# A change to a kernel

A Trainium2 kernel in Tile for eight cores. Each change is traced through the code before it is run; then its result is given, and at the end why.

## The inputs

The reference program's inputs, by name, type and shape, before any split over the cores:

~~~text
x: bfloat16 [8, 2048, 64]
adj: bfloat16 [2048, 2048]
L0_gnn_H: bfloat16 [2048, 64]
L0_gnn_W: bfloat16 [64, 64]
L0_gnn_W_ind: bfloat16 [64, 64]
L0_gnn_a_node: bfloat16 [64]
L0_gnn_a_gn: bfloat16 [64]
L0_gnn_a_ge: bfloat16 [64]
L0_gnn_fcW: bfloat16 [64, 128]
L0_gnn_fcb: bfloat16 [128]
L0_gnn_av: bfloat16 [128]
L1_gnn_W: bfloat16 [64, 64]
L1_gnn_a: bfloat16 [128, 1]
L2_gnn_intervention_value: bfloat16 [1, 64]
L2_gnn_W1: bfloat16 [64, 128]
L2_gnn_b1: bfloat16 [64]
L2_gnn_W2: bfloat16 [64, 64]
L2_gnn_b2: bfloat16 [64]
L3_gnn_embedding: bfloat16 [2048, 16]
L3_gnn_weight: bfloat16 [16, 3, 64, 64]
L3_gnn_bias: bfloat16 [16, 64]
~~~

## The kernel

This version passes the check below.

~~~python
import contextlib
import numpy as np
import ml_dtypes
import concourse.tile as tile
from concourse import mybir
F32 = mybir.dt.float32
BF = mybir.dt.bfloat16
I16 = mybir.dt.int16
I32 = mybir.dt.int32
A = mybir.AluOpType
AF = mybir.ActivationFunctionType
GROUP = [list(range(8))]
def input_shard_spec():
    return {"x": (("core_a", "core_b", "hbm"), None, None)}
def tpos(s):
    return (s % 2) * 8 + s // 2
def spos(t):
    return (t % 8) * 2 + t // 8
def col(ap):
    return ap.unsqueeze(1)
def bcast(ap, n):
    return ap.unsqueeze(2).to_broadcast([ap.shape[0], ap.shape[1], n])
def flat(ap):
    return ap.rearrange("p a b -> p (a b)")
def kernel(tc, ins, outs):
    nc = tc.nc
    V, S, P, T = nc.vector, nc.scalar, nc.gpsimd, nc.tensor
    cb = np.zeros((128, 5 * 128 + 1024), np.float32)
    cb[:, 0:128] = np.eye(128)
    cb[:, 128:256] = np.triu(np.ones((128, 128)), 1)
    cb[:, 256:384] = np.eye(128) - np.eye(128, k=-1)
    rst = np.ones(1024)
    rst[::64] = 0
    cb[:, 384:1408] = rst[None, :]
    cb[:, 1408:1536] = np.eye(128) - np.eye(128, k=1)
    cb[:, 1536:] = np.eye(128, k=1)
    cb_d = nc.inline_tensor(cb.astype(ml_dtypes.bfloat16), name="const_bf")
    ci = np.zeros((128, 1024), np.int16)
    ci[:, 0:512] = np.arange(512)[None, :]
    ci[:, 512:] = np.arange(512)[None, :] + 1
    ci_d = nc.inline_tensor(ci, name="const_i16")
    with contextlib.ExitStack() as ctx:
        M = ctx.enter_context(tc.sbuf_pool(name="main", bufs=1))
        def mt(shape, dt, name):
            return M.tile(list(shape), dt, name=name)
        x0 = mt([128, 8, 2, 64], BF, "x0")
        Hb = mt([128, 8, 2, 64], BF, "Hb")
        cbt = mt([128, 5 * 128 + 1024], BF, "cbt")
        cit = mt([128, 1024], I16, "cit")
        W0 = mt([64, 64], BF, "W0")
        vecs = mt([128, 8], BF, "vecs")
        V.memset(vecs[:], 0.0)
        xin = ins["x"][0].rearrange("(h q p) f -> h p q f", h=2, p=128)
        Hin = ins["L0_gnn_H"][:, :].rearrange("(h q p) e -> h p q e", h=2, p=128)
        nc.sync.dma_start(x0[:, :, 0, :], xin[0])
        nc.scalar.dma_start(x0[:, :, 1, :], xin[1])
        nc.sync.dma_start(Hb[:, :, 0, :], Hin[0])
        nc.scalar.dma_start(Hb[:, :, 1, :], Hin[1])
        nc.sync.dma_start(cbt[:], cb_d[:, :])
        nc.scalar.dma_start(W0[:], ins["L0_gnn_W"][:, :])
        nc.scalar.dma_start(vecs[0:64, 0:1], col(ins["L0_gnn_a_gn"][:]))
        nc.scalar.dma_start(vecs[0:64, 1:2], col(ins["L0_gnn_a_node"][:]))
        nc.sync.dma_start(cit[:], ci_d[:, :])
        x0s = x0[:].rearrange("p q h f -> p (q h) f")
        ident, tri, bdif, rstm = cbt[:, 0:128], cbt[:, 128:256], cbt[:, 256:384], cbt[:, 384:1408]
        dif, shf = cbt[:, 1408:1536], cbt[:, 1536:1664]
        iota_p, iota_pm = cit[:, 0:512], cit[:, 512:1024]
        BD0 = mt([128, 2, 130], BF, "BD0")
        BD1 = mt([128, 2, 65], BF, "BD1")
        ABC = mt([128, 2, 128], BF, "ABC")
        FC = mt([128, 2, 128], BF, "FC")
        W1g = mt([64, 64], BF, "W1g")
        WS = mt([128, 3, 8, 64], BF, "WS")
        W1B = mt([128, 2, 2, 64], BF, "W1B")
        W2B = mt([128, 2, 64], BF, "W2B")
        MB = mt([128, 2, 64], BF, "MB")
        BB = mt([128, 8, 64], BF, "BB")
        emb = mt([128, 16, 16], BF, "emb")
        embP = nc.dram_tensor("emb_by_dim", [16, 2, 8, 128], BF, kind="Internal")
        w1 = mt([64, 128], BF, "w1")
        w2 = mt([64, 64], BF, "w2")
        b1s = mt([128, 1], BF, "b1s")
        b2c = mt([64, 1], BF, "b2c")
        b2b = mt([128, 64], BF, "b2b")
        one_c = mt([128, 1], F32, "one_c")
        mone_c = mt([128, 1], F32, "mone_c")
        warm = mt([128, 1], F32, "warm")
        V.memset(one_c[:], 1.0)
        V.memset(mone_c[:], -1.0)
        S.activation(warm[:], mone_c[:], AF.Exp)
        for z in (BD0, BD1, ABC, FC, BB, W1B, W2B, MB):
            V.memset(z[:], 0.0)
        for h in range(2):
            hp = slice(64 * h, 64 * h + 64)
            nc.scalar.dma_start(BD0[hp, h, 0:64], ins["L0_gnn_W"][:, :])
            nc.scalar.dma_start(BD0[hp, h, 66:130], ins["L0_gnn_W_ind"][:, :])
        G_ = nc.gpsimd
        G_.dma_start(vecs[0:64, 2:3], col(ins["L0_gnn_a_ge"][:]))
        G_.dma_start(vecs[:, 3:4], col(ins["L0_gnn_av"][:]))
        G_.dma_start(vecs[:, 7:8], col(ins["L0_gnn_fcb"][:]))
        for h in range(2):
            G_.dma_start(FC[64 * h:64 * h + 64, h, :], ins["L0_gnn_fcW"][:, :])
        G_.dma_start(vecs[0:64, 5:6], ins["L1_gnn_a"][0:64, :])
        G_.dma_start(vecs[0:64, 6:7], ins["L1_gnn_a"][64:128, :])
        G_.dma_start(W1g[:], ins["L1_gnn_W"][:, :])
        for h in range(2):
            G_.dma_start(BD1[64 * h:64 * h + 64, h, 0:64], ins["L1_gnn_W"][:, :])
        G_.dma_start(w1[:], ins["L2_gnn_W1"][:, :])
        G_.dma_start(w2[:], ins["L2_gnn_W2"][:, :])
        for h in range(2):
            G_.dma_start(b1s[64 * h:64 * h + 64, :], col(ins["L2_gnn_b1"][:]))
        G_.dma_start(b2c[:], col(ins["L2_gnn_b2"][:]))
        G_.dma_start(b2b[:], ins["L2_gnn_b2"][:].unsqueeze(0).to_broadcast([128, 64]))
        G_.dma_start(emb[:], ins["L3_gnn_embedding"][:, :].rearrange("(p j) d -> p j d", j=16))
        Win = ins["L3_gnn_weight"]
        for k in range(3):
            for h in range(2):
                G_.dma_start(WS[64 * h:64 * h + 64, k], Win[:, k].rearrange("(e t) i o -> t i e o", t=2)[h])
        for s in range(8):
            G_.dma_start(BB[16 * s:16 * s + 16, s, :], ins["L3_gnn_bias"][:, :])
        adjT = mt([128, 16, 2048], BF, "adjT")
        for k in range(16):
            nc.sync.dma_start(adjT[:, k, :], ins["adj"][:, k * 128:(k + 1) * 128], transpose=True)
        SA = ctx.enter_context(tc.sbuf_pool(name="sharea", bufs=1))
        maskA = SA.tile([128, 8, 2048], BF, name="maskA", offset=0)
        EP = SA.tile([128, 8, 2048], BF, name="EP", offset=0)
        SH = ctx.enter_context(tc.sbuf_pool(name="share", bufs=1))
        CS = SH.tile([128, 16, 512], BF, name="CS", offset=0)
        ONT = SH.tile([128, 64, 128], BF, name="ONT", offset=16384)
        maskB = SH.tile([128, 8, 2048], BF, name="maskB", offset=0)
        def mask(k):
            return maskA[:, k, :] if k < 8 else maskB[:, k - 8, :]
        def emit_mask(k):
            V.tensor_scalar(mask(k), adjT[:, k, :], 0.5, None, A.is_gt)
        xa = mt([128, 16, 64], F32, "xa")
        hin = mt([128, 16, 64], BF, "hin")
        LNP = ctx.enter_context(tc.sbuf_pool(name="lnp", bufs=1))
        def layernorm(xs, c):
            st = LNP.tile([128, 8, 6], F32, name="ln_st")
            ms = LNP.tile([128, 8], F32, name="ln_ms")
            d = LNP.tile([128, 8], F32, name="ln_d")
            m2 = LNP.tile([128, 8], F32, name="ln_m2")
            nb = LNP.tile([128, 8], F32, name="ln_nb")
            yi = LNP.tile([128, 8], I32, name="ln_y")
            xc = LNP.tile([128, 5, 64], BF, name="ln_xc")
            b = 8 * c
            for s in range(8):
                V.bn_stats(st[:, s, :], xs[:, b + s, :])
            V.tensor_tensor(d[:], st[:, :, 1], st[:, :, 4], A.subtract)
            V.tensor_tensor(m2[:], st[:, :, 2], st[:, :, 5], A.add)
            V.scalar_tensor_tensor(d[:], d[:], 16.0, d[:], A.mult, A.mult)
            V.tensor_tensor(ms[:], st[:, :, 1], st[:, :, 4], A.add)
            V.scalar_tensor_tensor(d[:], d[:], 64e-5, m2[:], A.add, A.add)
            V.tensor_scalar(yi[:], d[:].bitcast(I32), 1, None, A.logical_shift_right)
            V.tensor_scalar(yi[:], yi[:], -1, 0x5F3759DF, A.mult, A.add)
            y = yi[:].bitcast(F32)
            for c0, c1 in ((-0.5, 1.5), (-4.0, 12.0)):
                V.tensor_tensor(m2[:], y, y, A.mult)
                V.scalar_tensor_tensor(m2[:], m2[:], c0, d[:], A.mult, A.mult)
                V.scalar_tensor_tensor(y, m2[:], c1, y, A.add, A.mult)
            V.scalar_tensor_tensor(nb[:], ms[:], -0.5, y, A.mult, A.mult)
            for s in range(5, 8):
                S.activation(hin[:, b + s, :], xs[:, b + s, :], AF.Relu, bias=nb[:, s:s + 1], scale=y[:, s:s + 1])
            for s in range(5):
                V.tensor_scalar(xc[:, s, :], xs[:, b + s, :], y[:, s:s + 1], nb[:, s:s + 1], A.mult, A.add)
            V.tensor_scalar(hin[:, b:b + 5, :], xc[:], 0.0, None, A.max)
        def transpose_hin(PS, dst, c):
            tp = PS.tile([128, 8, 128], BF, name="tr")
            for q in range(4 * c, 4 * c + 4):
                T.transpose(tp[:, q, :], flat(hin[:, 2 * q:2 * q + 2, :]), ident)
            cs = slice(4 * c, 4 * c + 4)
            (V.tensor_copy if c else S.copy)(dst[:, cs, :], tp[:, cs, :])
        with contextlib.ExitStack() as l0:
            L = l0.enter_context(tc.sbuf_pool(name="l0", bufs=1))
            LW = l0.enter_context(tc.sbuf_pool(name="l0w", bufs=3))
            PS = l0.enter_context(tc.psum_pool(name="ps0", bufs=1))
            def p_small(shape, dt=F32):
                return PS.tile(shape, dt, name="sm")
            def p_big():
                return PS.tile([128, 1024], F32, name="dp", bufs=2)
            nz = PS.tile([128, 512], F32, name="nz")
            layernorm(x0s, 0)
            wtp = p_small([64, 64], BF)
            T.transpose(wtp[:], W0[:], ident[0:64, 0:64])
            wt = L.tile([64, 2, 64], BF, name="wt")
            for d in range(2):
                S.copy(wt[:, d, :], wtp[:])
            fp = p_small([128, 2])
            T.matmul(fp[:], flat(wt[:]), vecs[0:64, 0:2], start=True, stop=True)
            for h in range(2):
                hp = slice(64 * h, 64 * h + 64)
                S.copy(BD0[hp, h, 64:66], fp[hp, 0:2])
            layernorm(x0s, 1)
            hT = L.tile([128, 8, 128], BF, name="hT")
            HN = L.tile([128, 16, 64], BF, name="HN")
            GN = L.tile([128, 16], BF, name="GN")
            HH = L.tile([128, 16, 64], BF, name="HH")
            GD = L.tile([128, 2, 16], BF, name="GD")
            WH = L.tile([128, 16, 65], BF, name="WH")
            XI = L.tile([128, 16, 65], BF, name="XI")
            sraw = L.tile([128, 16], F32, name="sraw")
            wnode = L.tile([128, 16], F32, name="wnode")
            PAIR = L.tile([128, 16, 2, 64], BF, name="PAIR")
            V.memset(XI[:, :, 64], 1.0)
            for u in range(4):
                if u % 2 == 0:
                    transpose_hin(PS, hT, u // 2)
                pp = p_big()
                for i in range(2):
                    T.matmul(pp[:, 512 * i:512 * i + 260], hT[:, 2 * u + i, :], flat(BD0[:]), start=True, stop=True)
                pv = pp[:].rearrange("p (i c) -> p i c", c=512)[:, :, 0:260].rearrange("p i (s c) -> p i s c", c=130)
                ss = slice(4 * u, 4 * u + 4)
                o4 = lambda ap: ap.rearrange("p (i s) c -> p i s c", s=2)
                S.copy(o4(HN[:, ss, :]), pv[:, :, :, 0:64])
                V.tensor_copy(GN[:, ss].rearrange("p (i s) -> p i s", s=2), pv[:, :, :, 64])
                V.tensor_copy(sraw[:, ss].rearrange("p (i s) -> p i s", s=2), pv[:, :, :, 65])
                S.copy(o4(XI[:, ss, 0:64]), pv[:, :, :, 66:130])
            V.scalar_tensor_tensor(sraw[:], sraw[:], 0.2, sraw[:], A.mult, A.max)
            S.activation(wnode[:], sraw[:], AF.Exp)
            V.tensor_tensor(WH[:, :, 0:64], HN[:], bcast(wnode[:], 64), A.mult)
            V.tensor_copy(WH[:, :, 64], wnode[:])
            Hm = L.tile([128, 16, 64], BF, name="Hm")
            OE = L.tile([128, 8, 512], BF, name="OE")
            cum = L.tile([128, 16, 64], BF, name="cum")
            Rk = L.tile([128, 16, 64], BF, name="Rk")
            cnt = L.tile([128, 16], BF, name="cnt")
            st0 = L.tile([128, 16], F32, name="st0")
            Rd = L.tile([128, 16, 64], BF, name="Rd")
            V.tensor_scalar(Hm[:], Hb[:].rearrange("p q h e -> p (q h) e"), 0.0, None, A.is_gt)
            for c in range(4):
                cs = slice(4 * c, 4 * c + 4)
                V.tensor_tensor_scan(flat(cum[:, cs, :]), rstm[:, 0:256], flat(Hm[:, cs, :]), 0.0, A.mult, A.add)
            V.tensor_copy(cnt[:], cum[:, :, 63])
            stp = p_small([128, 16])
            T.matmul(stp[:], tri, cnt[:], start=True, stop=True)
            V.tensor_copy(st0[:], stp[:])
            V.tensor_tensor(Rk[:], cum[:], Hm[:], A.mult)
            rdp = PS.tile([128, 1024], F32, name="dp", bufs=2)
            for c in range(2):
                T.matmul(rdp[:, 512 * c:512 * c + 512], dif, flat(Rk[:, 8 * c:8 * c + 8, :]), start=True, stop=False)
                T.matmul(rdp[:, 512 * c:512 * c + 512], shf, bcast(cnt[:, 8 * c:8 * c + 8], 64), start=False, stop=True)
            S.copy(flat(Rd[:]), rdp[:])
            vts = {}
            def started(q):
                for s in (2 * q, 2 * q + 1):
                    V.tensor_scalar(CS[:, s, :], iota_p, st0[:, s:s + 1], None, A.is_ge)
            def one_hot_nodes(q):
                for s in (2 * q, 2 * q + 1):
                    onp = PS.tile([128, 512], F32, name="tr")
                    for k in range(4):
                        kb = slice(128 * k, 128 * k + 128)
                        T.matmul(onp[:, kb], CS[:, s, kb], bdif, start=True, stop=True)
                    S.copy(flat(ONT[:, 4 * s:4 * s + 4, :]), onp[:])
            def one_hot_edges(q):
                oep = PS.tile([128, 512], F32, name="oe")
                for h in range(2):
                    s = 2 * q + h
                    T.matmul(oep[64 * h:64 * h + 64, :], Rd[:, s, :], CS[:, s, :], start=True, stop=True)
                V.tensor_tensor(OE[:, q, :], oep[:], iota_pm, A.is_equal)
            HL = Rk
            started(0)
            one_hot_edges(0)
            one_hot_nodes(0)
            started(1)
            started(2)
            hdp = p_big()
            gdp = p_small([128, 16])
            for c in range(2):
                T.matmul(hdp[:, 512 * c:512 * c + 512], dif, flat(HN[:, 8 * c:8 * c + 8, :]), start=True, stop=True)
            T.matmul(gdp[:], dif, GN[:], start=True, stop=True)
            S.copy(flat(HH[:]), hdp[:])
            V.tensor_copy(GD[:, 0], gdp[:])
            V.tensor_tensor(flat(HL[:]), hdp[:], flat(HH[:]), A.subtract)
            V.tensor_tensor(GD[:, 1], gdp[:], GD[:, 0], A.subtract)
            ap = p_small([128, 65])
            for s in range(16):
                for h in range(2):
                    T.matmul(ap[64 * h:64 * h + 64, :], Hm[:, s, :], WH[:, s, :], start=(s == 0), stop=(s == 15))
            one_hot_nodes(1)
            rden = L.tile([128, 1], F32, name="rden")
            agg = L.tile([128, 64], F32, name="agg")
            ah = L.tile([128, 128], BF, name="ah")
            mn = L.tile([128, 64], F32, name="mn0")
            V.reciprocal(rden[:], ap[:, 64:65])
            V.tensor_scalar(agg[:], ap[:, 0:64], rden[:], None, A.mult)
            V.tensor_copy(ah[:, 0:64], agg[:])
            V.tensor_scalar(mn[:], agg[:], 0.0, None, A.min)
            S.activation(mn[:], mn[:], AF.Exp)
            V.scalar_tensor_tensor(ah[:, 64:128], mn[:], -1.0, agg[:], A.add, A.max)
            tp2 = p_small([128, 64], BF)
            T.transpose(tp2[:], ah[0:64, :], ident[0:64, 0:64])
            ahT = L.tile([128, 2, 64], BF, name="ahT")
            for d in range(2):
                V.tensor_copy(ahT[:, d, :], tp2[:])
            fcb = L.tile([128, 1], F32, name="fcb")
            V.tensor_copy(fcb[:], vecs[:, 7:8])
            V.tensor_scalar(vecs[:, 4:5], vecs[:, 3:4], -1.0, None, A.mult)
            up = p_small([128, 128])
            T.matmul(up[:], FC[:, 1, :], flat(ahT[:]), start=True, stop=True)
            th = L.tile([128, 128], BF, name="th0")
            S.activation(th[:], up[:], AF.Tanh, bias=fcb[:])
            sp = p_small([128, 2])
            T.matmul(sp[:, 0:1], th[:], vecs[:, 3:4], start=True, stop=True)
            T.matmul(sp[:, 1:2], flat(ahT[:]), vecs[:, 2:3], start=True, stop=True)
            RE = L.tile([128, 2, 128], BF, name="RE")
            RS = L.tile([128, 2, 2], BF, name="RS")
            V.memset(RE[:], 0.0)
            V.memset(RS[:], 0.0)
            for h in range(2):
                hp = slice(64 * h, 64 * h + 64)
                V.tensor_scalar(RE[hp, h, 0:64], agg[hp, :], -1.0, None, A.mult)
                V.tensor_copy(RE[hp, h, 64:128], agg[hp, :])
                V.tensor_copy(RS[hp, h, 0:1], sp[hp, 1:2])
                S.activation(RS[hp, h, 1:2], sp[hp, 0:1], AF.Exp)
            P.tensor_tensor(WS[:, 0], WS[:, 0], WS[:, 2], A.subtract)
            P.tensor_tensor(WS[:, 2], WS[:, 2], WS[:, 2], A.add)
            rg = L.tile([128, 16], F32, name="rg")
            def pairs(u):
                zp = nz[:, 64 + 16 * u:80 + 16 * u].rearrange("p (j c) -> p j c", c=2)
                dpf = p_big()
                dp = dpf[:].rearrange("p (j c) -> p j c", c=128)
                for jj in range(8):
                    j = 8 * u + jj
                    s, k = j // 4, j % 4
                    kb = slice(128 * k, 128 * k + 128)
                    T.matmul(zp[:, jj, :], OE[:, s // 2, kb], RS[:, s % 2, :], start=True, stop=False)
                    T.matmul(zp[:, jj, 0:1], CS[:, s, kb], GD[:, 0, s:s + 1], start=False, stop=False)
                    T.matmul(zp[:, jj, 0:1], CS[:, s, kb], GD[:, 1, s:s + 1], start=False, stop=True)
                    T.matmul(dp[:, jj, :], OE[:, s // 2, kb], RE[:, s % 2, :], start=(jj % 4 == 0), stop=False, skip_group_check=True)
                    T.matmul(dp[:, jj, 0:64], CS[:, s, kb], HH[:, s, :], start=False, stop=False, skip_group_check=True)
                    T.matmul(dp[:, jj, 0:64], CS[:, s, kb], HL[:, s, :], start=False, stop=True, skip_group_check=True)
                beta = LW.tile([128, 8], F32, name="beta")
                ese = LW.tile([128, 8], BF, name="ese")
                S.activation(beta[:], zp[:, :, 0], AF.Tanh, scale=0.5)
                V.tensor_scalar(beta[:], beta[:], 0.5, 0.5, A.mult, A.add)
                V.tensor_copy(ese[:], zp[:, :, 1])
                qa = LW.tile([128, 8, 64], BF, name="qa")
                S.activation(qa[:], dp[:, :, 64:128], AF.Identity, bias=one_c[:])
                t1 = LW.tile([128, 8, 64], BF, name="t1")
                V.tensor_tensor(t1[:], dp[:, :, 0:64], bcast(beta[:], 64), A.mult)
                P.tensor_tensor(qa[:], qa[:], t1[:], A.add)
                V.tensor_scalar(t1[:], qa[:], 1.0, None, A.min)
                S.activation(t1[:], t1[:], AF.Exp, bias=mone_c[:])
                V.tensor_tensor(qa[:], qa[:], t1[:], A.max)
                Vt = LW.tile([128, 8, 65], BF, name="Vt")
                P.tensor_copy(Vt[:, :, 64], ese[:])
                P.tensor_tensor(Vt[:, :, 0:64], qa[:], bcast(ese[:], 64), A.mult)
                vts[u] = Vt
            def node_sums(u):
                gp = nz[:, 192 + 130 * (u % 2):322 + 130 * (u % 2)].rearrange("p (s c) -> p s c", c=65)
                for si in range(2):
                    s = 2 * u + si
                    for k in range(4):
                        T.matmul(gp[:, si, :], ONT[:, 4 * s + k, :], vts[u][:, 4 * si + k, :], start=(k == 0), stop=(k == 3))
                gs = slice(2 * u, 2 * u + 2)
                V.reciprocal(rg[:, gs], gp[:, :, 64])
                for si in range(2):
                    s = 2 * u + si
                    S.activation(PAIR[:, s, 1, :], gp[:, si, 0:64], AF.Identity, bias=mone_c[:], scale=rg[:, s:s + 1])
            eT2 = mt([128, 2, 128], BF, "eT2")
            II = mt([128, 64], BF, "II")
            b1a = mt([128, 1], F32, "b1a")
            b1b = mt([128, 1], F32, "b1b")
            rd = L.tile([128, 16], F32, name="rd")
            cg = L.tile([128, 16], F32, name="cg")
            df = WH[:, :, 0:64]
            xi = xa
            pst = {}
            def industry(g):
                ip = p_small([128, 4, 65])
                for si in range(4):
                    t = tpos(4 * g + si)
                    for k in range(16):
                        T.matmul(ip[:, si, :], adjT[:, k, t * 128:t * 128 + 128], XI[:, spos(k), :], start=(k == 0), stop=(k == 15))
                gs = slice(4 * g, 4 * g + 4)
                V.tensor_scalar(rd[:, gs], ip[:, :, 64], 1.0, None, A.max)
                V.reciprocal(rd[:, gs], rd[:, gs])
                V.tensor_tensor(PAIR[:, gs, 0, :], ip[:, :, 0:64], bcast(rd[:, gs], 64), A.mult)
                P.tensor_tensor(xi[:, gs, :], PAIR[:, gs, 0, :], x0s[:, gs, :], A.add)
            def attn_a(g):
                gs = slice(4 * g, 4 * g + 4)
                P.tensor_tensor(df[:, gs, :], PAIR[:, gs, 1, :], PAIR[:, gs, 0, :], A.subtract)
                tpp = PS.tile([128, 8, 128], BF, name="tr")
                for si in range(4):
                    T.transpose(tpp[:, si, :], PAIR[:, 4 * g + si].rearrange("p k f -> p (k f)"), ident)
                PT = LW.tile([128, 512], BF, name="PT", bufs=1)
                S.copy(PT[:].rearrange("p (s n) -> p s n", n=128), tpp[:, 0:4, :])
                pst[g] = PT
            def attn_b(g):
                PT = pst[g]
                thp = LW.tile([128, 2, 512], BF, name="thp", bufs=1)
                for k2 in range(2):
                    upp = PS.tile([128, 512], F32, name="oe")
                    T.matmul(upp[:], FC[:, k2, :], PT[:], start=True, stop=True)
                    S.activation(thp[:, k2, :], upp[:], AF.Tanh, bias=fcb[:])
                pst[g] = thp
            def attn_c(g):
                thp = pst[g]
                gs = slice(4 * g, 4 * g + 4)
                dps = nz[:, 460:464]
                for si in range(4):
                    T.matmul(dps[:, si:si + 1], thp[:, 1, 128 * si:128 * si + 128], vecs[:, 3:4], start=True, stop=False)
                    T.matmul(dps[:, si:si + 1], thp[:, 0, 128 * si:128 * si + 128], vecs[:, 4:5], start=False, stop=True)
                S.activation(cg[:, gs], dps, AF.Tanh, scale=0.5)
                V.tensor_scalar(cg[:, gs], cg[:, gs], 0.5, 0.5, A.mult, A.add)
                for s in range(4 * g, 4 * g + 4):
                    V.scalar_tensor_tensor(xa[:, s, :], df[:, s, :], cg[:, s:s + 1], xi[:, s, :], A.mult, A.add)
            def prepare():
                wtp = p_small([64, 64], BF)
                T.transpose(wtp[:], W1g[:], ident[0:64, 0:64])
                wt1 = L.tile([64, 2, 64], BF, name="wt1")
                for d in range(2):
                    V.tensor_copy(wt1[:, d, :], wtp[:])
                yield
                fp = p_small([128, 2])
                T.matmul(fp[:], flat(wt1[:]), vecs[0:64, 5:7], start=True, stop=True)
                for h in range(2):
                    hp = slice(64 * h, 64 * h + 64)
                    V.tensor_copy(BD1[hp, h, 64:65], fp[hp, 1:2])
                    V.tensor_copy(ABC[hp, h, :], fp[hp, 0:1].to_broadcast([64, 128]))
                yield
                w1d = L.tile([64, 2, 2, 64], BF, name="w1d")
                w2d = L.tile([64, 2, 64], BF, name="w2d")
                for d in range(2):
                    V.tensor_copy(w1d[:, :, d, :], w1[:].rearrange("o (k i) -> o k i", k=2))
                    V.tensor_copy(w2d[:, d, :], w2[:])
                tpa = p_small([128, 3, 64], BF)
                for k in range(2):
                    T.transpose(tpa[:, k, :], flat(w1d[:, k]), ident[0:64, 0:64])
                T.transpose(tpa[:, 2, :], flat(w2d[:]), ident[0:64, 0:64])
                yield
                for h in range(2):
                    hp = slice(64 * h, 64 * h + 64)
                    V.tensor_copy(W1B[hp, :, h, :], tpa[hp, 0:2, :])
                    V.tensor_copy(W2B[hp, h, :], tpa[hp, 2, :])
                yield
                mp = p_small([128, 65])
                T.matmul(mp[:, 0:64], flat(w2d[:]), W1B[0:64, 0, 0, :], start=True, stop=True)
                yield
                w1vd = L.tile([64, 2, 64], BF, name="w1vd")
                for d in range(2):
                    V.tensor_copy(w1vd[:, d, :], W1B[0:64, 0, 0, :])
                T.matmul(mp[:, 64:65], flat(w1vd[:]), b2c[:], start=True, stop=True)
                yield
                for h in range(2):
                    hp = slice(64 * h, 64 * h + 64)
                    V.tensor_copy(MB[hp, h, :], mp[hp, 0:64])
                V.tensor_copy(b1a[:], b1s[:])
                V.tensor_tensor(b1b[:], b1a[:], mp[:, 64:65], A.add)
                yield
                V.tensor_tensor(II[:], ident[:, 0:64], ident[:, 64:128], A.add)
                for g in range(2):
                    tpe = p_small([128, 128], BF)
                    T.transpose(tpe[:], flat(emb[:, 8 * g:8 * g + 8, :]), ident)
                    V.tensor_copy(eT2[:, g, :], tpe[:])
                    yield
                for j in range(8):
                    nc.sync.dma_start(embP[:, :, j, :], eT2[16 * j:16 * j + 16, :, :])
            prep = prepare()
            for u in range(13):
                if 0 <= u + 3 < 8:
                    started(u + 3)
                if 0 <= u + 1 < 8:
                    one_hot_edges(u + 1)
                if 0 <= u + 2 < 8:
                    one_hot_nodes(u + 2)
                if 0 <= u < 8:
                    pairs(u)
                if 3 <= u < 7:
                    industry(u - 3)
                if 2 <= u < 10:
                    node_sums(u - 2)
                for g, v in enumerate((5, 6, 8, 10)):
                    if u == v:
                        attn_a(g)
                    if u == v + 1:
                        attn_b(g)
                    if u == v + 2:
                        attn_c(g)
                        if g % 2 == 1:
                            layernorm(xa, g // 2)
                if u >= 0:
                    next(prep, None)
            for _ in prep:
                pass
            for k in range(8):
                emit_mask(k)
        with tc.sbuf_pool(name="l1", bufs=1) as L, tc.sbuf_pool(name="l1w", bufs=4) as LW:
            hT = L.tile([128, 8, 128], BF, name="hT1")
            Gb = L.tile([128, 2, 8, 128], BF, name="Gb")
            RP = L.tile([128, 16, 65], BF, name="RP")
            Kj = L.tile([128, 16], F32, name="Kj")
            F2 = L.tile([128, 16], F32, name="F2")
            with tc.psum_pool(name="psd", bufs=1) as PS:
                for c in range(2):
                    cs = slice(4 * c, 4 * c + 4)
                    ss = slice(8 * c, 8 * c + 8)
                    transpose_hin(PS, hT, c)
                    hr = PS.tile([128, 2, 512], F32, name=f"hr{c}")
                    for q in range(4):
                        T.matmul(hr[:, q // 2, 130 * (q % 2):130 * (q % 2) + 130], hT[:, 4 * c + q, :], flat(BD1[:]), start=True, stop=True)
                    hv = hr[:, :, 0:260].rearrange("p b (s c) -> p b s c", c=65)
                    b4 = lambda ap: ap.rearrange("p (b s) -> p b s", s=4)
                    S.activation(b4(Kj[:, ss]), hv[:, :, :, 64], AF.Exp, scale=0.8)
                    abp = PS.tile([128, 2, 512], F32, name="abp")
                    for h in range(2):
                        T.matmul(abp[:, h, :], ABC[:, h, :], flat(hT[:, cs, :]), start=True, stop=True)
                    S.activation(Gb[:, :, cs, :], abp[:].rearrange("p h (q n) -> p h q n", n=128), AF.Exp, scale=0.8)
                    S.activation(b4(F2[:, ss]), hv[:, :, :, 64], AF.Exp, scale=0.2)
                    V.tensor_copy(RP[:, ss, 64], F2[:, ss])
                    for b in range(2):
                        bs = slice(8 * c + 4 * b, 8 * c + 4 * b + 4)
                        V.tensor_tensor(RP[:, bs, 0:64], hv[:, b, :, 0:64], bcast(F2[:, bs], 64), A.mult)
            with tc.psum_pool(name="pse", bufs=1) as PS:
                op = PS.tile([128, 4, 512], F32, name="op")
                Gf = Gb[:].rearrange("p h q n -> p (h q n)")
                kinds = "DADPDADPADPADPAD"
                tiles = {}
                def weights(k):
                    s = spos(k)
                    kind = kinds[k]
                    if k >= 8:
                        emit_mask(k)
                    pt = LW.tile([128, 2048], BF, name="pp" if kind == "P" else "pt", bufs=2 if kind == "P" else 4)
                    if kind == "D":
                        V.tensor_scalar(pt[:], Gf, Kj[:, s:s + 1], 1.0, A.mult, A.max)
                    else:
                        S.activation(pt[:], Gf, AF.Relu, bias=mone_c[:], scale=Kj[:, s:s + 1])
                    (P if kind == "P" else V).tensor_tensor(pt[:], pt[:], mask(k), A.mult)
                    tiles[k] = pt
                order = []
                for k in range(16):
                    for kk in range(k, min(k + 4, 16)):
                        if kk not in order and (kk == k or kinds[kk] == "P"):
                            order.append(kk)
                            weights(kk)
                    pt = tiles[k]
                    for m in ([mask(k), pt[:]] if kinds[k] != "D" else [pt[:]]):
                        for so in range(16):
                            t = tpos(so)
                            b, c = so // 4, so % 4
                            T.matmul(op[:, b, 65 * c:65 * c + 65], m[:, 128 * t:128 * t + 128], RP[:, spos(k), :], start=(k == 0 and c == 0), stop=(k == 15), skip_group_check=True)
                rr = L.tile([128, 16], F32, name="rr")
                hp_ = L.tile([128, 16, 64], F32, name="hp_")
                ex = L.tile([128, 16, 64], F32, name="ex1")
                for b in range(4):
                    bs = slice(4 * b, 4 * b + 4)
                    ov = op[:, b, 0:260].rearrange("p (s c) -> p s c", c=65)
                    V.reciprocal(rr[:, bs], ov[:, :, 64])
                    V.tensor_tensor(hp_[:, bs, :], ov[:, :, 0:64], bcast(rr[:, bs], 64), A.mult)
                    S.activation(ex[:, bs, :], hp_[:, bs, :], AF.Exp)
                    V.scalar_tensor_tensor(xa[:, bs, :], hp_[:, bs, :], 0.0, xa[:, bs, :], A.max, A.add)
                    V.scalar_tensor_tensor(xa[:, bs, :], ex[:, bs, :], 1.0, xa[:, bs, :], A.min, A.add)
                    if b % 2 == 1:
                        layernorm(xa, b // 2)
        with tc.sbuf_pool(name="l2", bufs=1) as L, tc.sbuf_pool(name="l2w", bufs=2) as LW:
            for h in range(2):
                nc.sync.dma_start(EP[64 * h:64 * h + 64], embP[:].rearrange("(e t) g j p -> t e (g j p)", t=2)[h:h + 1].to_broadcast([64, 8, 2048]))
            nc.sync.dma_start(hin[0:1, 0, :], ins["L2_gnn_intervention_value"][:, :])
            vT = L.tile([128, 8, 128], BF, name="vT")
            b2m = L.tile([128, 64], F32, name="b2m")
            V.tensor_scalar(b2m[:], b2b[:], -1.0, None, A.add)
            bm16 = b2m[:].unsqueeze(1).to_broadcast([128, 16, 64])
            bb16 = b2b[:].unsqueeze(1).to_broadcast([128, 16, 64])
            with tc.psum_pool(name="psg", bufs=1) as PS:
                transpose_hin(PS, vT, 0)
                transpose_hin(PS, vT, 1)
                P.tensor_tensor(xa[:], xa[:], bm16, A.add)
                vcur, hprev = hin, flat(vT[:])
                for st in range(3):
                    vn = L.tile([128, 16, 64], BF, name=f"vn{st}")
                    hn = L.tile([128, 1024], BF, name=f"hn{st}")
                    for c in range(2):
                        cs = slice(512 * c, 512 * c + 512)
                        ep = PS.tile([128, 512], F32, name="ep", bufs=2)
                        for s in range(16):
                            k = tpos(s)
                            for h in range(2):
                                T.matmul(ep[64 * h:64 * h + 64, :], vcur[:, s, :], adjT[:, k, 1024 * h + 512 * c:1024 * h + 512 * c + 512], start=(s == 0), stop=(s == 15))
                        eb = LW.tile([128, 512], BF, name="eb")
                        V.tensor_copy(eb[:, 0:256], ep[:, 0:256])
                        S.copy(eb[:, 256:512], ep[:, 256:512])
                        hp2 = PS.tile([128, 512], F32, name="hp2", bufs=2)
                        T.matmul(hp2[:], flat(W1B[:, 0] if st == 0 else MB[:]), hprev[:, cs], start=True, stop=False)
                        T.matmul(hp2[:], flat(W1B[:, 1]), eb[:], start=False, stop=True)
                        bias = b1a if st == 0 else b1b
                        V.tensor_scalar(hn[:, 512 * c:512 * c + 256], hp2[:, 0:256], bias[:], 0.0, A.add, A.max)
                        S.activation(hn[:, 512 * c + 256:512 * c + 512], hp2[:, 256:512], AF.Relu, bias=bias[:])
                        vp = PS.tile([128, 8, 64], F32, name="vp", bufs=2)
                        for q in range(4):
                            T.matmul(flat(vp[:, 2 * q:2 * q + 2, :]), hn[:, 512 * c + 128 * q:512 * c + 128 * q + 128], flat(W2B[:]), start=True, stop=True)
                        for q in range(2):
                            so = slice(8 * c + 4 * q, 8 * c + 4 * q + 4)
                            if st < 2:
                                V.tensor_tensor(vn[:, so, :], vp[:, 4 * q:4 * q + 4, :], bb16[:, 0:4, :], A.add)
                            else:
                                V.tensor_tensor(xa[:, so, :], xa[:, so, :], vp[:, 4 * q:4 * q + 4, :], A.add)
                    vcur, hprev = vn, hn[:]
        with tc.sbuf_pool(name="l3", bufs=1) as L, tc.sbuf_pool(name="l3w", bufs=3) as LW:
            every = [L.tile([128, 8, 4, 64], BF, name=f"every{g}") for g in range(4)]
            mine = [L.tile([128, 4, 64], BF, name=f"mine{g}") for g in range(4)]
            HD = L.tile([128, 2, 16, 2, 64], BF, name="HD")
            XR = L.tile([128, 16, 2, 64], BF, name="XR")
            TD = SH.tile([128, 4, 16, 128], BF, name="TD", offset=0)
            UR = SH.tile([128, 16 * 512], BF, name="UR", offset=16384)
            ring = [0]
            for c in range(2):
                layernorm(xa, c)
            with tc.psum_pool(name="psh", bufs=1) as PS, tc.collective(replica_groups=GROUP, shared_outs=[e[:] for e in every], sems=4) as cc:
                acc = PS.tile([128, 16, 64], F32, name="acc")
                def to_columns(src, i, engs):
                    tp = PS.tile([128, 16, 128], BF, name="tr")
                    for s in range(16):
                        T.transpose(tp[:, tpos(s), :], src[:, s].rearrange("p k f -> p (k f)"), ident)
                    f = tp[:].rearrange("p t (r j) -> p j (t r)", j=16)
                    for g in range(4):
                        gs = slice(4 * g, 4 * g + 4)
                        for b in range(2):
                            bs = slice(64 * b, 64 * b + 64)
                            (S.copy if engs[b] is S else engs[b].tensor_copy)(TD[:, i, gs, bs], f[:, gs, bs])
                def terms(i, width, tag, on_pool):
                    for g in range(2048 // width):
                        cs = slice(width * g, width * g + width)
                        n = width // 128
                        for e in range(8):
                            pool = on_pool(e)
                            if pool:
                                u = LW.tile([128, width], BF, name=tag)
                            else:
                                u = UR[:, ring[0]:ring[0] + width]
                                ring[0] = (ring[0] + width) % (16 * 512)
                            (P if pool else V).tensor_tensor(u[:, :], TD[:, i].rearrange("p j n -> p (j n)")[:, cs], EP[:, e, cs], A.mult)
                            for jj in range(n):
                                T.matmul(acc[:, n * g + jj, :], u[:, 128 * jj:128 * jj + 128], WS[:, i, e, :], start=False, stop=(i == 2 and e == 7), skip_group_check=True)
                        yield g
                for g in range(2):
                    T.matmul(flat(acc[:, 8 * g:8 * g + 8, :]), eT2[:, g, :], flat(BB[:]), start=True, stop=False, skip_group_check=True)
                for c in range(2):
                    cs = slice(8 * c, 8 * c + 8)
                    S.copy(HD[:, 0, cs, 0, :], hin[:, cs, :])
                    P.tensor_copy(HD[:, 0, cs, 1, :], hin[:, cs, :])
                to_columns(HD[:, 0], 0, (S, V))
                S.copy(XR[:, :, 0, :], xa[:])
                P.tensor_tensor(XR[:, :, 1, :], xa[:], XR[:, :, 0, :], A.subtract)
                to_columns(XR, 3, (S, S))
                yp = PS.tile([128, 16, 64], F32, name="yp", bufs=2)
                for s in range(16):
                    for so in range(16):
                        t = tpos(so)
                        T.matmul(yp[:, so, :], adjT[:, tpos(s), t * 128:t * 128 + 128], hin[:, s, :], start=(s == 0 and so % 8 == 0), stop=(s == 15), skip_group_check=True)
                Y, Z = HD[:, 1], HD[:, 0]
                def doubled(dst, src):
                    for c in range(4):
                        cs = slice(4 * c, 4 * c + 4)
                        (S.copy if c // 2 else V.tensor_copy)(dst[:, cs, :, :], src[:, cs, :].unsqueeze(2).to_broadcast([128, 4, 2, 64]))
                doubled(Y, yp)
                to_columns(Y, 1, (S, V))
                for _ in terms(0, 1024, "u", lambda e: e % 4 == 1):
                    pass
                zp = PS.tile([128, 16, 64], F32, name="yp", bufs=2)
                second = terms(1, 1024, "u", lambda e: e % 4 == 1)
                for c in range(2):
                    for s in range(8 * c, 8 * c + 8):
                        for so in range(16):
                            t = tpos(so)
                            T.matmul(zp[:, so, :], adjT[:, tpos(s), t * 128:t * 128 + 128], Y[:, s, 0, :], start=(s == 0 and so % 8 == 0), stop=(s == 15), skip_group_check=True)
                    if c == 0:
                        next(second)
                doubled(Z, zp)
                to_columns(Z, 2, (S, V))
                for _ in second:
                    pass
                for j in range(16):
                    T.matmul(acc[:, j, :], TD[:, 3, j, :], II[:], start=False, stop=False, skip_group_check=True)
                ov = outs[0][:, :, :].rearrange("b (p j) f -> p b j f", j=16)
                for g in terms(2, 512, "v", lambda e: e % 4 == 0):
                    gs = slice(4 * g, 4 * g + 4)
                    S.copy(mine[g][:], acc[:, gs, :])
                    n = cc.remote_dma_broadcast_einops(every[g][:].rearrange("p r s f -> p r (s f)"), flat(mine[g][:]), remote_sem=cc.sems[g], repeat="R p f -> S p R f")
                    cc.wait_inc(cc.sems[g], n, acquire=[every[g][:]])
                    for h in range(2):
                        [nc.sync, nc.scalar][h].dma_start(ov[:, 4 * h:4 * h + 4, gs, :], every[g][:, 4 * h:4 * h + 4, :, :])
~~~

## The check

Each version is built for the chip and then run in the instruction-level simulator with its race detector on. The run must end, and the outputs must be finite and agree with the reference within bounds. A version can fail by a data race, a semaphore race, a deadlock, NaN or inf, wrong values, a read of memory that it has not written, or a refusal by the build. The simulator fills memory that was never written with NaN and refuses most reads of bytes that still belong to an earlier tile. Tile gives a tile its slot at its first write; tiles of one tag take their slots in the order in which the code first writes them, while other ready work may be reordered; a deadlock over slots is found when the kernel is built.

## Change 1, to the kernel above

~~~diff
--- before.py
+++ after.py
@@ -601,23 +601,22 @@
             mine = [L.tile([128, 4, 64], BF, name=f"mine{g}") for g in range(4)]
             HD = L.tile([128, 2, 16, 2, 64], BF, name="HD")
             XR = L.tile([128, 16, 2, 64], BF, name="XR")
-            TD = SH.tile([128, 4, 16, 128], BF, name="TD", offset=0)
+            TD = SH.tile([128, 4, 2, 16, 64], BF, name="TD", offset=0)
             UR = SH.tile([128, 16 * 512], BF, name="UR", offset=16384)
             ring = [0]
             for c in range(2):
                 layernorm(xa, c)
             with tc.psum_pool(name="psh", bufs=1) as PS, tc.collective(replica_groups=GROUP, shared_outs=[e[:] for e in every], sems=4) as cc:
                 acc = PS.tile([128, 16, 64], F32, name="acc")
-                def to_columns(src, i, engs):
+                def to_columns(src, i, engs, pos=lambda t: t):
                     tp = PS.tile([128, 16, 128], BF, name="tr")
-                    for s in range(16):
-                        T.transpose(tp[:, tpos(s), :], src[:, s].rearrange("p k f -> p (k f)"), ident)
+                    for t in range(16):
+                        T.transpose(tp[:, t, :], src[:, pos(t)].rearrange("p k f -> p (k f)"), ident)
                     f = tp[:].rearrange("p t (r j) -> p j (t r)", j=16)
                     for g in range(4):
                         gs = slice(4 * g, 4 * g + 4)
                         for b in range(2):
-                            bs = slice(64 * b, 64 * b + 64)
-                            (S.copy if engs[b] is S else engs[b].tensor_copy)(TD[:, i, gs, bs], f[:, gs, bs])
+                            (S.copy if engs[b] is S else engs[b].tensor_copy)(TD[:, i, b, gs, :], f[:, gs, 64 * b:64 * b + 64])
                 def terms(i, width, tag, on_pool):
                     for g in range(2048 // width):
                         cs = slice(width * g, width * g + width)
@@ -629,7 +628,7 @@
                             else:
                                 u = UR[:, ring[0]:ring[0] + width]
                                 ring[0] = (ring[0] + width) % (16 * 512)
-                            (P if pool else V).tensor_tensor(u[:, :], TD[:, i].rearrange("p j n -> p (j n)")[:, cs], EP[:, e, cs], A.mult)
+                            (P if pool else V).tensor_tensor(u[:, :].rearrange("p (j b x) -> p j b x", b=2, x=64), TD[:, i, :, n * g:n * g + n, :].rearrange("p b j x -> p j b x"), EP[:, e, cs].rearrange("p (j b x) -> p j b x", b=2, x=64), A.mult)
                             for jj in range(n):
                                 T.matmul(acc[:, n * g + jj, :], u[:, 128 * jj:128 * jj + 128], WS[:, i, e, :], start=False, stop=(i == 2 and e == 7), skip_group_check=True)
                         yield g
@@ -639,39 +638,40 @@
                     cs = slice(8 * c, 8 * c + 8)
                     S.copy(HD[:, 0, cs, 0, :], hin[:, cs, :])
                     P.tensor_copy(HD[:, 0, cs, 1, :], hin[:, cs, :])
-                to_columns(HD[:, 0], 0, (S, V))
+                to_columns(HD[:, 0], 0, (V, S), spos)
                 S.copy(XR[:, :, 0, :], xa[:])
                 P.tensor_tensor(XR[:, :, 1, :], xa[:], XR[:, :, 0, :], A.subtract)
-                to_columns(XR, 3, (S, S))
+                to_columns(XR, 3, (S, S), spos)
                 yp = PS.tile([128, 16, 64], F32, name="yp", bufs=2)
-                for s in range(16):
-                    for so in range(16):
-                        t = tpos(so)
-                        T.matmul(yp[:, so, :], adjT[:, tpos(s), t * 128:t * 128 + 128], hin[:, s, :], start=(s == 0 and so % 8 == 0), stop=(s == 15), skip_group_check=True)
+                for c in range(2):
+                    for b in range(2):
+                        for s in range(8 * c, 8 * c + 8):
+                            for t in range(8 * b, 8 * b + 8):
+                                T.matmul(yp[:, t, :], adjT[:, tpos(s), t * 128:t * 128 + 128], hin[:, s, :], start=(s == 0 and t % 8 == 0), stop=(s == 15), skip_group_check=True)
                 Y, Z = HD[:, 1], HD[:, 0]
                 def doubled(dst, src):
                     for c in range(4):
                         cs = slice(4 * c, 4 * c + 4)
                         (S.copy if c // 2 else V.tensor_copy)(dst[:, cs, :, :], src[:, cs, :].unsqueeze(2).to_broadcast([128, 4, 2, 64]))
                 doubled(Y, yp)
-                to_columns(Y, 1, (S, V))
+                to_columns(Y, 1, (V, S))
                 for _ in terms(0, 1024, "u", lambda e: e % 4 == 1):
                     pass
                 zp = PS.tile([128, 16, 64], F32, name="yp", bufs=2)
                 second = terms(1, 1024, "u", lambda e: e % 4 == 1)
                 for c in range(2):
-                    for s in range(8 * c, 8 * c + 8):
-                        for so in range(16):
-                            t = tpos(so)
-                            T.matmul(zp[:, so, :], adjT[:, tpos(s), t * 128:t * 128 + 128], Y[:, s, 0, :], start=(s == 0 and so % 8 == 0), stop=(s == 15), skip_group_check=True)
+                    for b in range(2):
+                        for k in range(8 * c, 8 * c + 8):
+                            for t in range(8 * b, 8 * b + 8):
+                                T.matmul(zp[:, t, :], adjT[:, k, t * 128:t * 128 + 128], Y[:, k, 0, :], start=(k == 0 and t % 8 == 0), stop=(k == 15), skip_group_check=True)
                     if c == 0:
                         next(second)
                 doubled(Z, zp)
-                to_columns(Z, 2, (S, V))
+                to_columns(Z, 2, (V, S))
                 for _ in second:
                     pass
                 for j in range(16):
-                    T.matmul(acc[:, j, :], TD[:, 3, j, :], II[:], start=False, stop=False, skip_group_check=True)
+                    T.matmul(acc[:, j, :], TD[:, 3, :, j, :], II[:], start=False, stop=False, skip_group_check=True)
                 ov = outs[0][:, :, :].rearrange("b (p j) f -> p b j f", j=16)
                 for g in terms(2, 512, "v", lambda e: e % 4 == 0):
                     gs = slice(4 * g, 4 * g + 4)
~~~

### Trace

1. Hunks, in order.
 - a. `TD` goes from `[128, 4, 16, 128]` to `[128, 4, 2, 16, 64]`, pool `SH`, offset 0, next to `UR` at 16384.
 - b. `to_columns` gets a `pos` argument. The loop variable becomes the column block `t`, and the evacuation writes `TD[:, i, b, gs, :]`. PSUM tag "tr".
 - c. `terms` multiplies with views `p j b x` of `u`, `TD` and `EP`.
 - d. Calls for 0 and 3 pass `spos`; the engine pairs become `(V, S)` except for 3.
 - e. `yp` is written at `t` instead of `so`, in loops c, b, s, t.
 - f. `zp` is likewise written at `t`, with `adjT[:, k, ...]` and `Y[:, k, 0, :]`.
 - g. The matmul with `II` takes `TD[:, 3, :, j, :]` as stationary operand.

2. Hunk a, bytes. The old size was 4·16·128·2 = 16384 bytes per partition. The new size is 4·2·16·64·2 = 16384. The end still meets the start of `UR` exactly, and `UR` (16·512·2 = 16384) ends at 32768, where `maskB` also ends. The extent taken over from `CS` and `maskB` has not changed, so neither has the release that `TD`'s first write waits on.

3. Hunk b, permutation. Does `tp[:, t]` receive the same block as before? Formerly slot s went to `tpos(s) = (s % 2) * 8 + s // 2`. Now t reads `spos(t) = (t % 8) * 2 + t // 8`.
 - t=0: s=0, and tpos(0)=0.
 - t=1: s=2, and tpos(2)=1.
 - t=8: s=1, and tpos(1)=8.
 - t=15: s=15, and tpos(15)=15.
 The two are inverse, so calls 0 and 3, whose sources `hin` and `xa` are in slot order, fill `tp` as before.

4. Hunk b, evacuation. `f` has shape [128, 16, 128]. Its column (t r) merges, because t steps 128 and r steps 16 over 8 values. `f[:, gs, 64 * b:64 * b + 64]` is [128, 4, 64], and so is `TD[:, i, b, gs, :]`. The groups g=0..3 and b=0,1 cover all of TD[:, i]: 2·16·64 = 2048 elements. No element of TD[:, i] is left unwritten.

5. Banks of "tr". The tile is 16·128·2 = 4096 bytes, two banks. Columns 0..63 of `f` are t=0..7, bytes 0..2047, the first bank; columns 64..127 are the second. With `(V, S)`, VectorE reads the first bank and ScalarE the second. Swapping the engines keeps them in separate banks. The PSUM page of the Trainium skill forbids two engines in one bank and quadrant at once; here they are apart, and Tile orders TensorE against each reader. The copies write bf16 into SBUF, so PSUM's narrow-write rule does not arise.

6. Hunk c, shapes.
 - Width 1024: n=8 and g=0,1. `u` becomes [128, 8, 2, 64]. `TD[:, i, :, 8g:8g+8, :]` is [128, 2, 8, 64], rearranged to [128, 8, 2, 64]. The `EP` slice matches.
 - Width 512: n=4 and g=0..3. The shapes are [128, 4, 2, 64], and the last g takes j=12..15.
 Order: u column 128·jj + 64b + x takes TD at j = n·g + jj, half b, position x, the same as the old column 64b + x of row j. `EP`'s contiguous column splits the same way. Values agree.

7. Hunk c, legality. Is a third free dimension allowed for `tensor_tensor`? The TD operand has steps 64 (j), 1024 (b) and 1 (x). The Trainium skill's DVE operand page gives this instruction's layout as three 3-D patterns, and the SBUF page carries the partition count separately from the step pairs. Three free dimensions fit, and 1024 fits a 16-bit step. No later dimension leaves the tensor's row: the largest offset stays inside 8192 elements. The same operand on GpSimd lies wholly in SBUF. The innermost run of 64 keeps step 1. All inputs start at partition 0, hence in one quadrant.

8. Ring and pool tag. `ring[0]` still advances by `width`, with the same slices and the same number of "u" and "v" tiles. The matmuls read `u[:, 128*jj:...]` whole after the multiply wrote all n·128 columns. Slot order and release conditions are untouched.

9. Hunk e, accumulation. `yp` is 16·64·4 = 4096 bytes: t=0..7 in one bank, t=8..15 in the next.
 - c=0, b=0: s=0, t=0 has start and clears the first bank's bits. t=1..7 at s=0 find clear bits and overwrite; s=1..7 add.
 - c=0, b=1: s=0, t=8 starts the second bank.
 - c=1, b=0: s=8 adds with no start; s=15 has stop.
 - c=1, b=1: s=15, t=15 ends.
 Each start is the first write in its bank for the group. Every t gets 16 contributions, `adjT[:, tpos(s), ...]` with `hin[:, s, :]`, as before. Only the output position changed, from so to tpos(so).

10. Who reads the new order of `yp`? `doubled(Y, yp)` copies position for position, so Y is in t order. `to_columns(Y, 1, (V, S))` uses the default `pos`, the identity, giving tp[:, t] = Y[:, t]. Consistent. In `doubled`, V takes positions 0..7 and S takes 8..15, again one bank each.

11. Hunk f. Y[:, k] is node block k, paired with `adjT[:, k, t * 128:...]`. For k=0, t=0 and t=8 start their banks; k=0..7 run for both b under c=0, then `next(second)`, then k=8..15. The sum over k is complete. `second` reads TD[:, 1] and EP; TD[:, 1] was filled by the preceding call. `zp` is in t order, and `to_columns(Z, 2, ...)` uses the identity. Z overwrites HD[:, 0], whose readers, the transposes of call 0, were emitted earlier and are tracked. Could an index remain in slot order? Uses of Y are the transposes and `zp` alone, and of Z the transposes alone. None does.

12. Hunk g. `TD[:, 3, :, j, :]` is [128, 2, 64], steps 1024 and 1, 128 columns in order 64b + x; out is [128, 64]. Does a stationary operand with two free dimensions build? It cannot be flattened, and every other stationary operand in the code is flat. The moving operand `bcast(cnt[...], 64)` is already 3-D in the kernel, so dimensions of a matmul operand can differ from the output's. The SBUF page describes any engine operand as step pairs, stationary included. The tensor engine page limits the column step for fast weight load to 1024, and the inner step is 1. The Trainium skill does not say how a two-run pattern is treated there; this stays the residual doubt. In values, output partition 64b + x is the same node as before, matching `u`'s columns.

13. Weighing. Index order, accumulation starts, bank use and bytes all close. The riskiest access is the split stationary operand in hunk g, whose 128 columns of bf16 follow the order written by `TD[:, i, b, gs, :]`; next is the three-dimension multiply, closed by the 3-D layout. Forecast: the version should pass, with a refusal by the build over the split operand as the chief alternative.

Verdict before the run: it passes the check (chance of passing: 84 in 100).

### Result

The version was refused by the build.

~~~text
AssertionError: matmul: the stationary operand (lhsT) lowers to [[8192, 128], [1024, 2], [1, 64]], which must be a [K, M] pattern with exactly one free dimension (got 3 dims including the partition dim); slice or rearrange lhsT so its free dims merge (the compiler back end: "RHS AP can only have one free dimension")
~~~

## Trying a fix

Step 12 of the trace asked about this operand but left it as a doubt. The message lists [step, count] pairs of `TD[:, 3, :, j, :]`. One partition row is 4·2·16·64 = 8192 elements over 128 partitions; `b` steps 16·64 = 1024, twice; `x` steps 1, 64 times. After the first 64 elements the next half starts at 1024, not 64, so the two free dimensions cannot merge. The line `TD = SH.tile([128, 4, 2, 16, 64], ...)` separated the halves; the `II` matmul then gathered them. The repair must supply stationary operands of one run each while keeping the half-major `TD`. Each half `TD[:, 3, b, j, :]` is such a run and owns output partitions 64b to 64b+63. The other stationary slices of this section, of `u`, `adjT`, `eT2` and the transposed sources, stay flat.

~~~diff
--- before.py
+++ after.py
@@ -672,5 +672,6 @@
                     pass
                 for j in range(16):
-                    T.matmul(acc[:, j, :], TD[:, 3, :, j, :], II[:], start=False, stop=False, skip_group_check=True)
+                    for b in range(2):
+                        T.matmul(acc[64 * b:64 * b + 64, j, :], TD[:, 3, b, j, :], II[:], start=False, stop=False, skip_group_check=True)
                 ov = outs[0][:, :, :].rearrange("b (p j) f -> p b j f", j=16)
                 for g in terms(2, 512, "v", lambda e: e % 4 == 0):
~~~

Each matmul now has one free dimension of 64 columns and all 128 contraction rows. Output starts at partition 0 or 64, as in `one_hot_edges`, and covers whole quadrants, whose accumulation bits the `BB` matmuls have set, so both halves add. No buffer or count grows. The width-1024 multiplies were emitted before the refusal; the remaining risk is a later refusal of their three free dimensions, or an ordering fault not yet reached. A pass is likely. Chance of passing: 90 in 100.

The patched version passed the check.

The run confirms that two flat stationary slices per `j` are accepted and sum correctly, and the check finds no further fault; the patched version was not run on a chip. The patch cures the fault and adds no ordering. It gives up one thing: the `II` product takes 32 matmuls of 64 stationary columns instead of 16 of 128. So the sentence "No buffer or count grows" above holds for the buffers, not for the number of matmuls. Another place to mend would be the layout of block 3, where `to_columns` writes it; the printed patch leaves it alone.

## Why change 1 failed

The rule comes from the message: in a plain matmul (no `perf_mode` such as DoubleRow), as here, a stationary operand is one `[K, M]` pattern with a single free dimension after merging. Before the change, `TD[:, 3, j, :]` was one run of 128 elements and met it. The Trainium skill's SBUF page describes operands in general by step and count pairs; for this operand the message's narrower limit decides.

On a chip. The build refuses this version, so no program exists and nothing reaches a chip.

The trace in hindsight. Step 12 found the place and weighed it wrongly, and step 13 still forecast a pass with the refusal only as the alternative. Step 12 noted that the operand "cannot be flattened, and every other stationary operand in the code is flat", then leaned on `bcast(cnt[...], 64)`. That is a moving operand, and its freedom says nothing about the stationary one. It also read the general description of step pairs as a licence, and left the rule itself as "residual doubt".

The printed code gave a sign, though not a proof: stationary tiles with several free dimensions are passed through `flat(...)`, as in `flat(wt[:])`, `flat(w2d[:])` and `flat(W1B[:, 1])`, while an unmerged pattern appears only on the moving side.

The byte counts of step 2, the permutation of step 3 and the accumulation starts of step 9 hold. The three-dimension multiplies of step 7, the other access that step 13 singled out, passed unchanged in the patched version.

To carry over. When a buffer's dims are reordered, lower each matmul's stationary slice of it to step and count pairs and check that its free dims merge into one; a moving operand with more free dims is no evidence for the stationary side.
